# A change to a kernel

A Trainium2 kernel in raw Bass. Each change is traced through the code before it is run; then its result is given, and at the end why.

## The inputs

The reference program's inputs, by name, type and shape:

~~~text
x: float32 [128, 128, 256]
ctx_1024: float32 [128, 128, 256]
mask_1x1xSxS2_ik1: int32 [1, 1, 128, 128]
L0_attn_Wq: float32 [256, 256]
L0_attn_bq: float32 [256]
L0_attn_Wk: float32 [256, 256]
L0_attn_bk: float32 [256]
L0_attn_Wv: float32 [256, 256]
L0_attn_bv: float32 [256]
L0_attn_Wo: float32 [256, 256]
L0_attn_bo: float32 [256]
L0_xattn_wq_w: float32 [256, 256]
L0_xattn_wq_b: float32 [256]
L0_xattn_wk_w: float32 [256, 256]
L0_xattn_wk_b: float32 [256]
L0_xattn_wv_w: float32 [256, 256]
L0_xattn_wv_b: float32 [256]
L0_xattn_wo_w: float32 [256, 256]
L0_xattn_wo_b: float32 [256]
L0_ffn_W_fc: float32 [1024, 256]
L0_ffn_ln_w: float32 [1024]
L0_ffn_ln_b: float32 [1024]
L0_ffn_W_proj: float32 [256, 1024]
~~~

## The kernel

This version passes the check below. Parts that the changes do not touch are left out, as marked.

~~~python
from contextlib import ExitStack
import concourse.bass as bass
from concourse import mybir
F32, F16, BF16, I32 = mybir.dt.float32, mybir.dt.float16, mybir.dt.bfloat16, mybir.dt.int32
ALU = mybir.AluOpType
ACT = mybir.ActivationFunctionType
AX = mybir.AxisListType
P = 128
B, S, D = 128, 128, 256
H = 16
HD = D // H
F = 1024
G = 4
NG = B // G
T = G * S
KT = D // P
FT = F // P
# ... lines 18 to 20 left out
QUADS = H // 4
VW = 32
# ... lines 23 to 29 left out
HI, LO = 0, 1
# ... lines 31 to 53 left out
        self.mhalf = sb("mhalf", [P, G])
# ... lines 55 to 58 left out
        self.cntW = sb("cntW", [P, 1])
        self.mfloor = sb("mfloor", [P, 1])
def allocators(nc, stack, program):
    sb = lambda name, shape, dt=F32: stack.enter_context(nc.sbuf_tensor(name, shape, dt))
    ps = lambda name, shape, dt=F32: stack.enter_context(nc.psum_tensor(name, shape, dt))
    sem = lambda name: program.enter_context(nc.semaphore(name))
    return sb, ps, sem
def wait(engine, sem, count):
    if not isinstance(count, int) or count > 0:
        engine.wait_ge(sem, count)
def decoder_layer_kernel(nc, ins, out):
    x2_dram = nc.dram_tensor("x2_scratch", (B, S, D), F32, kind="Internal").ap()
    with ExitStack() as stack:
        sb, _, _ = allocators(nc, stack, stack)
        sh = Shared(sb)
# ... lines 74 to 76 left out
def setup(nc, program, ins, sh):
    WT, wfcT, wpT, bcol, boB, lnwB, c2B = sh.WT, sh.wfcT, sh.wpT, sh.bcol, sh.boB, sh.lnwB, sh.c2B
    ident, ident16, identb, mhalf = sh.ident, sh.ident16, sh.identb, sh.mhalf
    maskB4, maskBT4, maskcT, cntW, mfloor = sh.maskB4, sh.maskBT4, sh.maskcT, sh.cntW, sh.mfloor
    with ExitStack() as stack:
        sb, ps, sem = allocators(nc, stack, program)
# ... lines 83 to 97 left out
        bank = ps("setup_bank", [P, 8, 512])
# ... lines 99 to 108 left out
        with nc.Block() as block:
# ... lines 110 to 119 left out
            def _(act):
# ... lines 121 to 131 left out
                for n in range(8):
                    act.wait_ge(w_T, n + 1)
                    nc.scalar.activation(WT[:, n, HI], bank[:, n, :].rearrange("p (k o) -> p k o", k=KT),
                                         ACT.Copy, scale=WS).then_inc(w_hi, 1)
            @block.gpsimd
            def _(pool):
# ... lines 138 to 140 left out
                nc.gpsimd.memset(mhalf[:, :], -0.5).then_inc(zeroed, 1)
                nc.gpsimd.memset(sh.eps[:, :], LN_EPS).then_inc(zeroed, 1)
# ... lines 143 to 146 left out
            @block.vector
            def _(dve):
                dve.wait_ge(total_done, 1)
                nc.vector.tensor_scalar(thr[:, :], bank[:, 7, 0:2], 1.0 / (F * D), GAMMA_EPS, ALU.mult, ALU.add).then_inc(gamma_done, 1)
                dve.wait_ge(gamma_done, 1)
                nc.vector.tensor_scalar(nthr[:, :], thr[:, :], -0.5, None, ALU.mult).then_inc(thr_done, 1)
                dve.wait_ge(thr_done, 1)
                nc.vector.tensor_scalar(thr[:, :], thr[:, :], 0.5, None, ALU.mult).then_inc(thr_done, 1)
# ... lines 155 to 157 left out
                for n in range(2):
                    dve.wait_ge(neg_done, n + 1)
                    nc.vector.scalar_tensor_tensor(fnat[:, n], fnat[:, n], thr[:, n:n + 1], neg[:, n],
                                                   ALU.is_gt, ALU.subtract).then_inc(tern_done, 1)
                for n in range(8):
                    dve.wait_ge(w_hi, n + 1)
                    nc.vector.scalar_tensor_tensor(WT[:, n, LO].rearrange("p k o -> p (k o)"), bank[:, n, :], WS,
                                                   WT[:, n, HI].rearrange("p k o -> p (k o)"),
                                                   ALU.mult, ALU.subtract).then_inc(w_lo, 1)
                dve.wait_ge(small_in, 16 * NSMALL)
                nc.vector.tensor_scalar(bcol[:, :, :], bcol[:, :, :], WS, None, ALU.mult).then_inc(scaled, 1)
                for c in range(2 * KT):
                    last = nc.vector.tensor_copy(bvB[:, HI, c], bv_col[:, c:c + 1].broadcast_to([P, P]))
                last.then_inc(bv_split, 1)
                dve.wait_ge(bv_split, 1)
                for c in range(2 * KT):
                    last = nc.vector.tensor_tensor(bvB[:, LO, c], bv_col[:, c:c + 1].broadcast_to([P, P]), bvB[:, HI, c], ALU.subtract)
# ... lines 175 to 178 left out
                for kt in range(KT):
                    dve.wait_ge(f_T, kt + 1)
                    nc.vector.tensor_copy(wfcT[:, kt].rearrange("p (a h) -> p a h", a=2), bank[:, 2 * kt:2 * kt + 2, :]).then_inc(f_out, 1)
                dve.wait_ge(f_T, KT + 1)
                nc.vector.tensor_copy(wpT[:, :, :].rearrange("p (a t) d -> p a (t d)", a=4), bank[:, 4:8, :]).then_inc(f_out, 1)
                nc.vector.tensor_copy(wpT32[:, :, :].rearrange("p (a t) d -> p a (t d)", a=4), bank[:, 4:8, :]).then_inc(f_out, 1)
                dve.wait_ge(c2_mm, 1)
                nc.vector.tensor_copy(c2B[:, :], bank[:, 0, 0:D]).then_inc(c2_done, 1)
                dve.wait_ge(bo_mm, 1)
                nc.vector.scalar_tensor_tensor(boB[:, :, :].rearrange("p n d -> p (n d)"), bank[:, 2, :], 1.0 / WS,
                                               boB[:, :, :].rearrange("p n d -> p (n d)"), ALU.mult, ALU.add).then_inc(bo_done, 1)
# ... lines 190 to 194 left out
                nc.vector.tensor_reduce(cntW[:, :], maskc[:, :], AX.X, ALU.add).then_inc(cnt_done, 1)
                for n in range(4):
                    nc.vector.tensor_scalar(maskB4[:, n], maskc[:, :], NEG, None, ALU.mult)
                dve.wait_ge(cnt_done, 1)
                nc.vector.tensor_scalar(mfloor[:, :], cntW[:, :], 0.0, NEG, ALU.is_le, ALU.mult).then_inc(cnt_done, 1)
                dve.wait_ge(cnt_done, 2)
                nc.vector.tensor_scalar(mfloor[:, :], mfloor[:, :], MASKED * HD ** 0.5 * SHIFT, None, ALU.add).then_inc(cnt_done, 1)
                nc.vector.tensor_scalar(cntW[:, :], cntW[:, :], WS, None, ALU.mult).then_inc(cnt_done, 1)
                dve.wait_ge(m_T, 1)
                nc.vector.tensor_copy(maskcT[:, :], bank[:, 1, 0:S]).then_inc(m_out, 1)
                for n in range(G):
                    nc.vector.tensor_scalar(maskBT4[:, n], bank[:, 1, 0:S], NEG, None, ALU.mult).then_inc(m_out, 1)
            @block.tensor
            def _(pe):
                pe.wait_ge(consts, 3)
                pe.wait_ge(abs_done, 2)
                nc.tensor.matmul(bank[:, 7, 0:2], ones[:, :], asum[:, :], start=True, stop=True).then_inc(total_done, 1)
                pe.wait_ge(gamma_done, 1)
                pe.wait_ge(w_in, 16 * 8)
                for n in range(8):
                    for mt in range(KT):
                        for kt in range(KT):
                            last = nc.tensor.transpose(bank[:, n, kt * D + mt * P:kt * D + (mt + 1) * P],
# ... lines 218 to 223 left out
                for kt in range(KT):
                    for t in range(FT):
                        last = nc.tensor.transpose(bank[:, 2 * kt + t // 4, (t % 4) * P:(t % 4 + 1) * P],
                                                   fc[:, t, kt * P:(kt + 1) * P], ident[:, :])
                    last.then_inc(f_T, 1)
                for t in range(FT):
                    for m in range(KT):
                        o = (t % 2) * D + m * P
                        last = nc.tensor.transpose(bank[:, 4 + t // 2, o:o + P], pj[:, m, t * P:(t + 1) * P], ident[:, :])
# ... lines 233 to 235 left out
                for t in range(FT):
                    last = nc.tensor.matmul(bank[:, 0, 0:D], lnbB[:, t], wpT32[:, t], start=(t == 0), stop=(t == FT - 1))
                last.then_inc(c2_mm, 1)
                pe.wait_ge(bv_split, 2)
                for n, wo in enumerate((SO, XO)):
                    for m, (a, wp) in enumerate(SPLITS):
                        for kt in range(KT):
                            last = nc.tensor.matmul(bank[:, 2, n * D:(n + 1) * D], bvB[:, a, n * KT + kt], WT[:, wo, wp, kt],
                                                    start=(m == 0 and kt == 0), stop=(m == 2 and kt == KT - 1))
                last.then_inc(bo_mm, 1)
                pe.wait_ge(mc_done, 1)
                nc.tensor.transpose(bank[:, 1, 0:S], maskc[:, :], ident[:, :]).then_inc(m_T, 1)
class Chain:
    def __init__(self, name, sb, ps, sem, first_weight):
        n = name
# ... lines 251 to 257 stand in the diff
        self.ve = sb(n + "_ve", [P, G])
        self.rstd = sb(n + "_rstd", [P, G])
        self.xn = sb(n + "_xn", [P, G, D])
        self.xb = sb(n + "_xb", [P, G, D])
        self.xhl = sb(n + "_xhl", [P, 2, KT, T], F16)
        self.qk = sb(n + "_qk", [P, 4, KT, T], F16)
        self.stk = sb(n + "_stk", [P, 2, FT // 2, KT, T], F16)
        self.vals = sb(n + "_vals", [P, G, H, VW])
        self.prob = sb(n + "_prob", [P, 2, 4, T])
        self.oT = self.qk[:, :, :, :].rearrange("p a k t -> p (a k t)").bitcast(F32).rearrange("p (q t) -> p q t", q=QUADS)
        self.mx = sb(n + "_mx", [P, G * H])
        self.negm = sb(n + "_negm", [P, G * H], F16)
        self.negmT = sb(n + "_negmT", [H, T], F16)
        self.rec = sb(n + "_rec", [P, QUADS, G * 4])
        self.att = sb(n + "_att", [P, G, D])
        self.ahl = sb(n + "_ahl", [P, 2, KT, T], F16)
        self.bk = ps(n + "_bk", [P, 4, 512])
# ... lines 275 to 278 left out
        self.var_ready = sem(n + "_var_ready")
        self.rstd_ready = sem(n + "_rstd_ready")
        self.xn_ready = sem(n + "_xn_ready")
        self.xb_ready = sem(n + "_xb_ready")
        self.xT_ready = sem(n + "_xT_ready")
        self.xhi_ready = sem(n + "_xhi_ready")
        self.xlo_ready = sem(n + "_xlo_ready")
        self.qk_mm = sem(n + "_qk_mm")
        self.qk_hi = sem(n + "_qk_hi")
        self.qk_lo = sem(n + "_qk_lo")
        self.v_mm = sem(n + "_v_mm")
        self.v_ready = sem(n + "_v_ready")
# ... lines 291 to 300 left out
        self.o_out = sem(n + "_o_out")
        self.oT_ready = sem(n + "_oT_ready")
        if self.cross:
            self.den_ready = sem("cross_den_ready")
        self.rec_ready = sem(n + "_rec_ready")
        self.ao_ready = sem(n + "_ao_ready")
        self.aT_ready = sem(n + "_aT_ready")
        self.ahi_ready = sem(n + "_ahi_ready")
        self.alo_ready = sem(n + "_alo_ready")
        self.op_mm = sem(n + "_op_mm")
        self.op_out = sem(n + "_op_out")
        self.y_ready = sem(n + "_y_ready")
def attention(nc, program, ins, sh, x2_dram):
    x_groups = ins.x.rearrange("(n b) s d -> n s b d", b=G)
    ctx_groups = ins.ctx.rearrange("(n b) s d -> n s b d", b=G)
    x2_groups = x2_dram.rearrange("(n b) s d -> n s b d", b=G)
    with ExitStack() as stack:
        sb, ps, sem = allocators(nc, stack, program)
        slf = Chain("self", sb, ps, sem, 0)
        crs = Chain("cross", sb, ps, sem, 4)
        cin = sb("ctx_in", [P, G, D])
# ... lines 322 to 331 stand in the diff
        c_loaded, cT_ready, chi_ready, clo_ready = sem("c_loaded"), sem("cT_ready"), sem("chi_ready"), sem("clo_ready")
        earg_ready, ew_ready, ecnt_ready = sem("earg_ready"), sem("ew_ready"), sem("ecnt_ready")
        u_mm, ue_ready, stored = sem("u_mm"), sem("ue_ready"), sem("stored")
        def present(g):
            return g if not isinstance(g, int) or 0 <= g < NG else None
        def step(slot, i):
            slot(crs, slf, present(i - 1), present(i), present(i + 1), present(i))
            slot(slf, crs, present(i + 1), present(i - 1), present(i), present(i + 2))
        def steps(engine, slot):
            for i in range(-2, 2):
                step(slot, i)
            with engine.Fori(2, NG - 2) as i:
                step(slot, i)
            for i in range(NG - 2, NG + 1):
                step(slot, i)
        def out_bank(ch, qd):
            return ch.bk[:, 2, :] if qd == QUADS - 1 else (slf if ch.cross else crs).bk[:, 2 + qd % 2, :]
# ... lines 349 to 356 stand in the diff
                sp.dma_start(ch.stk[to:to + HD, :, j // 2], ch.qk[rows, parts]).then_inc(ch.stacked, 16)
        def sp_slot(sp, y, x, att, tail, proj, norm):
            if proj is not None and present(proj + 1) is not None:
                if x.cross:
                    ctx_group = ctx_groups[proj + 1]
                    sp.wait_ge(cT_ready, proj + 1)
                    sp.dma_start(cin[:, :, :], ctx_group).then_inc(c_loaded, 16)
                else:
                    x_group = x_groups[proj + 1]
# ... lines 366 to 378 stand in the diff
                    wait(pool, stored, 16 * tail)
                else:
                    wait(pool, crs.xb_ready, tail)
                pool.wait_ge(x.op_out, tail + 1)
                y_out = yout if x.cross else crs.src
                nc.gpsimd.tensor_tensor(y_out[:, :, :], x.att[:, :, :], x.xb[:, :, :], ALU.add).then_inc(x.y_ready, 1)
            if proj is not None:
                pool.wait_ge(x.xn_ready, proj + 1)
# ... lines 387 to 428 stand in the diff
                    act.activation(ew[:, :, :].rearrange("p b h -> p (b h)"), earg[:, :], ACT.Exp, scale=HD ** -0.5).then_inc(ew_ready, 1)
                act.wait_ge(y.mT_ready, att + 1)
                wait(act, y.m_in, 32 * att)
                act.activation(y.negmT[:, :], y.bk[0:H, 0, 0:T // 2].bitcast(F16), ACT.Copy).then_inc(y.mT_out, 1)
                act.wait_ge(y.mT_out, att + 1)
                for r in range(2):
# ... lines 435 to 452 stand in the diff
                    act.activation(y.prob[:, qd % 2, n % 4], y.bk[:, n % 4, :], ACT.Exp, scale=EXP_SCALE).then_inc(y.exp_done, 1)
# ... lines 454 to 463 stand in the diff
            dve.wait_ge(ch.s_mm, 8 * g + m + 1)
            o = 2 * (m % 2)
            dve.tensor_reduce(ch.mx[:, 8 * m:8 * m + 8].rearrange("p (j r) -> p r j", r=2),
# ... lines 467 to 488 stand in the diff
                              ALU.mult).then_inc(ch.ao_ready, 1)
        def dve_slot(y, x, att, tail, proj, norm):
            dve = nc.vector
            def maxima(*eights):
                if att is not None:
# ... lines 494 to 525 stand in the diff
                    dve.tensor_scalar(y.negm[:, :], y.mx[:, :], sh.mfloor[:, :], -1.0 / SHIFT, ALU.max, ALU.mult).then_inc(y.negm_ready, 1)
                    dve.wait_ge(y.negm_ready, att + 1)
# ... lines 528 to 540 stand in the diff
            if norm is not None:
                if y.cross:
                    dve.wait_ge(slf.y_ready, norm + 1)
                else:
                    dve.wait_ge(slf.loaded, 16 * norm + 16)
                for b in range(G):
                    dve.bn_stats(y.stats[:, b], y.src[:, b]).then_inc(y.stats_done, 1)
                dve.wait_ge(y.stats_done, 4 * norm + 4)
                dve.memset(held[:, :], 0.0)
                for b in range(G):
                    last = dve.bn_aggr(y.mv[:, b], y.stats[:, b])
                last.then_inc(y.moments, 1)
                dve.wait_ge(y.moments, norm + 1)
                dve.tensor_scalar(y.ve[:, :], y.mv[:, :, 1], LN_EPS, None, ALU.add).then_inc(y.var_ready, 1)
            if norm is not None:
                dve.wait_ge(y.rstd_ready, norm + 1)
                for b in range(G):
                    last = dve.tensor_scalar(y.xn[:, b], y.src[:, b], y.mv[:, b, 0:1], y.rstd[:, b:b + 1],
                                             ALU.subtract, ALU.mult)
                last.then_inc(y.xn_ready, 1)
            if att is not None:
                for qd in range(QUADS - 1):
                    dve.wait_ge(y.pv_done, 4 * att + qd + 1)
                    dve.tensor_copy(y.oT[:, qd], out_bank(y, qd)).then_inc(y.o_out, 1)
                    if qd:
                        dve_normalise(dve, y, att, qd - 1)
                dve_normalise(dve, y, att, QUADS - 2)
        def tile_product(ch, bank, w, tile, moving):
            for n, (a, wp) in enumerate(SPLITS):
                for kt in range(KT):
                    last = nc.tensor.matmul(ch.bk[:, bank, :], sh.WT[:, w, wp, kt, tile * P:(tile + 1) * P], moving[:, a, kt, :],
                                            start=(n == 0 and kt == 0), stop=(n == 2 and kt == KT - 1))
            return last
        def token_product(ch, bank, w, b, tokens):
            for n, (a, wp) in enumerate(SPLITS):
                for kt in range(KT):
                    last = nc.tensor.matmul(ch.bk[:, bank, (b % 2) * D:(b % 2 + 1) * D], tokens[:, a, kt, b * S:(b + 1) * S],
                                            sh.WT[:, w, wp, kt, :], start=(n == 0 and kt == 0), stop=(n == 2 and kt == KT - 1))
            return last
        def turn(ch, bank, src):
            for kt in range(KT):
                for b in range(G):
                    last = nc.tensor.transpose(ch.bk[:, bank + kt, b * S:(b + 1) * S], src[:, b, kt * P:(kt + 1) * P], sh.ident[:, :])
            return last
        def pe_scores(pe, ch, g, m):
            b, eight = divmod(m, 2)
# ... lines 587 to 592 stand in the diff
                for r in range(2):
                    pe.matmul(ch.bk[:, 2 * (m % 2) + r, :], sh.identb[:, :], sh.maskB4[:, :, :], start=True, stop=False, skip_group_check=True)
            for j in range(4):
                for r in range(2):
                    rows = slice(HALF * r, HALF * r + STACK)
                    last = pe.matmul(ch.bk[:, 2 * (m % 2) + r, j * S:(j + 1) * S], ch.stk[rows, 0, j, eight, b * S:(b + 1) * S],
                                     ch.stk[rows, 1, j, eight, b * S:(b + 1) * S], start=not ch.cross, stop=True, skip_group_check=True)
            last.then_inc(ch.s_mm, 1)
        def pe_shifted(pe, ch, g, n):
            if n == 0:
# ... lines 603 to 607 left out
            if ch.cross:
                pe.matmul(ch.bk[:, n % 4, :], sh.identb[:, :], sh.maskBT4[:, :, :], start=True, stop=False, skip_group_check=True)
            rows = slice(HALF * (n % 2), HALF * (n % 2 + 1))
            for b in range(G):
                last = pe.matmul(ch.bk[:, n % 4, b * S:(b + 1) * S], ch.stk[rows, 1, n // 2 % 4, n // 8, b * S:(b + 1) * S],
                                 ch.stk[rows, 0, n // 2 % 4, n // 8, b * S:(b + 1) * S], start=not ch.cross, stop=True, skip_group_check=True)
            last.then_inc(ch.st_mm, 1)
        def pe_values(pe, ch, g, qd):
            pe.wait_ge(ch.exp_done, 16 * g + 4 * qd + 4)
            if qd == 2:
                pe.wait_ge(ch.o_out, 4 * g + 1)
            for b in range(G):
                for jq in range(4):
                    last = pe.matmul(out_bank(ch, qd)[32 * jq:32 * jq + VW, b * S:(b + 1) * S], ch.vals[:, b, 4 * qd + jq, :],
                                     ch.prob[:, qd % 2, jq, b * S:(b + 1) * S], start=True, stop=True, skip_group_check=True)
            last.then_inc(ch.pv_done, 1)
        def pe_turn_outputs(pe, ch, g, qd):
            pe.wait_ge(ch.o_out, 4 * g + qd + 1)
            for b in range(G):
                last = pe.transpose(turned_bank(ch, qd)[:, b * S:(b + 1) * S], ch.oT[:, qd, b * S:(b + 1) * S], sh.ident[:, :])
            last.then_inc(ch.oT_ready, 1)
        def pe_slot(y, x, att, tail, proj, norm):
            pe = nc.tensor
            other = chl if x.cross else x.xhl
            def scores(*eights):
                if att is not None:
                    for m in eights:
# ... lines 635 to 689 stand in the diff
            if att is not None:
                pe.wait_ge(y.negm_ready, att + 1)
                for b in range(G):
# ... lines 693 to 701 stand in the diff
                tiles(2, 3)
            if att is not None and y.cross:
                for b in range(G):
                    last = pe.matmul(y.bk[:, 2 + b // 2, (b % 2) * D:(b % 2 + 1) * D], sh.maskcT[:, :],
# ... lines 706 to 721 stand in the diff
                            pe.wait_ge(x.v_ready, 2 * proj + 2)
                        if tail is not None:
                            pe.wait_ge(x.op_out, tail + 1)
                    if qd > 0:
                        pe_values(pe, y, att, qd - 1)
                    if qd > 1:
                        pe_turn_outputs(pe, y, att, qd - 2)
                pe_turn_outputs(pe, y, att, QUADS - 2)
                pe_values(pe, y, att, QUADS - 1)
                pe.wait_ge(y.ao_ready, 4 * att + 2)
        with nc.Block() as block:
            @block.sync
            def _(sp):
                sp.dma_start(slf.src[:, :, :], x_groups[0]).then_inc(slf.loaded, 16)
                sp.dma_start(cin[:, :, :], ctx_groups[0]).then_inc(c_loaded, 16)
# ... lines 737 to 739 left out
            @block.gpsimd
            def _(pool):
                for ch in (slf, crs):
                    nc.gpsimd.memset(ch.vals[:, :, :, :], 0.0).then_inc(primed, 1)
# ... lines 744 to 750 left out
                for ch in (slf, crs):
                    nc.gpsimd.memset(ch.vals[:, :, :, HD:HD + 1], WS).then_inc(primed, 1)
                steps(pool, lambda *a: pool_slot(pool, *a))
            @block.scalar
# ... lines 755 to 757 left out
            @block.vector
            def _(dve):
                steps(dve, dve_slot)
            @block.tensor
            def _(pe):
                steps(pe, pe_slot)
def ffn(nc, program, sh, x2_dram, out):
# ... lines 765 to 768 left out
    with ExitStack() as stack:
        sb, ps, sem = allocators(nc, stack, program)
        src = sb("ffn_src", [P, 2, G, D])
        stats = sb("ffn_stats", [P, G, 6])
        mv = sb("ffn_mv", [P, G, 2])
        ve = sb("ffn_ve", [P, G])
        rstd = sb("ffn_rstd", [P, G])
        nmr = sb("ffn_nmr", [P, G])
        xn = sb("ffn_xn", [P, G, D])
        xc = sb("ffn_xc", [P, 2, G, D])
        xhl = sb("ffn_xhl", [P, 2, 2, KT, 2 * S], F16)
# ... lines 780 to 785 left out
        chl = sb("chl", [P, 2, 2, FT, S], F16)
        yn = sb("yn", [P, 2, D])
        y = sb("ffn_y", [P, 2, G, D])
# ... lines 789 to 796 left out
        moments, var_ready, rstd_ready = sem("ffn_moments"), sem("ffn_var_ready"), sem("ffn_rstd_ready")
        nmr_ready, xn_ready, xc_ready = sem("ffn_nmr_ready"), sem("ffn_xn_ready"), sem("ffn_xc_ready")
        xT_ready, xhi_ready, xlo_ready = sem("ffn_xT_ready"), sem("ffn_xhi_ready"), sem("ffn_xlo_ready")
        h_mm, hid_ready, hstats_done, hmv_ready = sem("h_mm"), sem("hid_ready"), sem("hstats_done"), sem("hmv_ready")
        hve_ready, hrstd_ready = sem("hve_ready"), sem("hrstd_ready")
        cen_ready, cenT_ready, chi_ready, clo_ready = sem("cen_ready"), sem("cenT_ready"), sem("cenhi_ready"), sem("cenlo_ready")
# ... lines 803 to 823 left out
        def pool_body(i):
            pool = nc.gpsimd
            for u in range(BODY):
                k, c = BODY * i + u, u % G
                half, n = 1 - u // G, 2 * i + u // G + 1
                if c == 0 and here(4 * n):
                    pool.wait_ge(moments, n + 1)
                    pool.tensor_tensor(ve[:, :], mv[:, :, 1], sh.eps[:, :], ALU.add).then_inc(var_ready, 1)
                    pool.wait_ge(var_ready, n + 1)
                    wait(pool, xn_ready, 2 * n)
                    pool.tensor_tensor(rstd[:, :], ve[:, :], sh.mhalf[:, :], ALU.pow).then_inc(rstd_ready, 1)
                if c == 0 and here(k):
                    pool.wait_ge(xn_ready, 2 * n)
                    wait(pool, y_ready, 4 * n - 8)
                    pool.tensor_tensor(xc[:, 1 - half], src[:, 1 - half], sh.c2B[:, :].unsqueeze(1).broadcast_to([P, G, D]),
                                       ALU.add).then_inc(xc_ready, 1)
                if here(k - 1):
                    v = (u - 1) % BODY
                    pool.wait_ge(hmv_ready, k)
                    pool.tensor_tensor(hve[:, v:v + 1], hmv[:, v, 1:2], sh.eps[:, 0:1], ALU.add).then_inc(hve_ready, 1)
                    pool.wait_ge(hve_ready, k)
                    pool.tensor_tensor(hrstd[:, v:v + 1], hve[:, v:v + 1], sh.mhalf[:, 0:1], ALU.pow).then_inc(hrstd_ready, 1)
                if here(k - 2):
                    h, b = (u - 2) % BODY // G, (u - 2) % G
                    if b == 0:
                        m = 2 * i + (u - 2) // G
                        pool.wait_ge(xc_ready, m + 1)
                        wait(pool, stored[h], 16 * (i + (u - 2) // BODY))
                    pool.wait_ge(yn_ready, k - 1)
                    pool.tensor_tensor(y[:, h, b], yn[:, u % 2], xc[:, h, b], ALU.add).then_inc(y_ready, 1)
        def act_body(i):
            act = nc.scalar
            for u in range(BODY):
# ... lines 857 to 861 left out
                if here(k - 1):
                    act.wait_ge(cenT_ready, k)
                    act.activation(chl[:, (u - 1) % 2, HI].rearrange("p (a t) s -> p a (t s)", a=2), cbk[:, :, :], ACT.Copy).then_inc(chi_ready, 1)
                if u % 2 == 0 and here(k + 2):
                    act.wait_ge(xT_ready, pair + 2)
                    act.activation(xhl[:, (u // 2 + 1) % 2, HI], xbk[:, :, :], ACT.Copy).then_inc(xhi_ready, 1)
                if here(k - 2):
# ... lines 869 to 871 left out
                    wait(act, y_ready, k - 3)
                    act.activation(yn[:, u % 2], ybk[:, 0:D], ACT.Copy, scale=hrstd[:, v:v + 1]).then_inc(yn_ready, 1)
                if c % 2 and here(4 * n):
# ... lines 875 to 878 left out
                    last.then_inc(xn_ready, 1)
        def dve_body(i):
            dve = nc.vector
            for u in range(BODY):
# ... lines 883 to 890 left out
                if c == 1 and here(4 * n):
                    dve.wait_ge(rstd_ready, n + 1)
                    dve.scalar_tensor_tensor(nmr[:, :], mv[:, :, 0], -1.0, rstd[:, :], ALU.mult, ALU.mult).then_inc(nmr_ready, 1)
                if here(k):
# ... lines 895 to 902 left out
                    dve.scalar_tensor_tensor(cen[:, u % 2], hid[:, u % 2], hmv[:, u, 0:1], sh.lnwB[:, :],
                                             ALU.subtract, ALU.mult).then_inc(cen_ready, 1)
                if here(k - 1):
                    dve.wait_ge(chi_ready, k)
                    dve.tensor_tensor(chl[:, (u - 1) % 2, LO].rearrange("p (a t) s -> p a (t s)", a=2), cbk[:, :, :],
                                      chl[:, (u - 1) % 2, HI].rearrange("p (a t) s -> p a (t s)", a=2), ALU.subtract).then_inc(clo_ready, 1)
                if u % 2 == 0 and here(k + 2):
                    dve.wait_ge(xhi_ready, pair + 2)
                    r = (u // 2 + 1) % 2
                    dve.tensor_tensor(xhl[:, r, LO], xbk[:, :, :], xhl[:, r, HI], ALU.subtract).then_inc(xlo_ready, 1)
# ... lines 913 to 917 left out
        def pe_body(i):
            pe = nc.tensor
            for u in range(BODY):
                k, pair = BODY * i + u, BODY // 2 * i + u // 2
                if here(k):
                    if u % 2 == 0:
                        pe.wait_ge(xlo_ready, pair + 1)
# ... lines 925 to 931 left out
                if here(k - 1):
                    pe.wait_ge(cen_ready, k)
                    wait(pe, clo_ready, k - 1)
# ... lines 935 to 937 left out
                if u % 2 == 0 and here(k + 2):
                    pe.wait_ge(xn_ready, pair + 2)
# ... lines 940 to 943 left out
                    last.then_inc(xT_ready, 1)
                if here(k - 2):
                    pe.wait_ge(clo_ready, k - 1)
                    wait(pe, yn_ready, k - 2)
# ... lines 948 to 990 left out
~~~

## The check

Each version is built for the chip and then run in the instruction-level simulator with its race detector on. The run must end, and the outputs must be finite and agree with the reference within bounds. A version can fail by a data race, a semaphore race, a deadlock, NaN or inf, wrong values, a read of memory that it has not written, or a refusal by the build. The simulator fills memory that was never written with NaN and refuses most reads of bytes that still belong to an earlier tile. The race detector takes semaphore waits and drains, with what follows from them, as order. Queue order serves between TensorE's matmuls and transposes, except in the row-tile case below; on another engine it does not order a compute instruction's write after an earlier compute instruction's read, whatever the distance. It also counts as data races, when nothing orders them, two engines on one PSUM bank and 32-partition quadrant, reads included; two matmuls from different row tiles of one tiling mode into one bank and quadrant; and two Pool instructions in which different Q7 cores both read or both write the same 16 partitions, the cores being counted from each operand's start partition. A wait on an engine's compute instruction covers its earlier compute instructions. Most reads of SBUF or PSUM bytes last written under another tensor's name are refused, padding included.

## Change 1, to the kernel above

~~~diff
--- before.py
+++ after.py
@@ -251,7 +251,8 @@
         self.cross = name == "cross"
         self.wq, self.wk, self.wv, self.wo = range(first_weight, first_weight + 4)
         self.which = 1 if self.cross else 0
-        self.order = (2, 3, 0, 1) if self.cross else (0, 1, 2, 3)
+        self.qv = 2 if self.cross else 0
+        self.ko = 0 if self.cross else 2
         self.src = sb(n + "_src", [P, G, D])
         self.stats = sb(n + "_stats", [P, G, 6])
         self.mv = sb(n + "_mv", [P, G, 2])
@@ -322,10 +323,8 @@
         chl = sb("ctx_hl", [P, 2, KT, T], F16)
         earg = sb("earg", [P, G * H])
         ew = sb("ew", [P, G, H])
-        ecnt = sb("ecnt", [P, G, H])
-        ue = sb("ue", [P, G, D])
-        nsum = sb("nsum", [P, QUADS, G, 4 * HD])
-        dsum = sb("dsum", [P, QUADS, G * 4])
+        ue = sb("ue", [P, G, H, HD + 1])
+        total = sb("total", [P, QUADS, G, 4, HD + 1])
         yout = sb("yout", [P, G, D])
         held = sb("held_wait", [P, 1])
         primed = sem("primed")
@@ -349,8 +348,7 @@
         def turned_bank(ch, qd):
             return ch.bk[:, 1, :] if qd == QUADS - 1 else (slf if ch.cross else crs).bk[:, (0, 1, 3)[qd], :]
         def stack_rows(sp, ch, g, block):
-            parts, done, count = ((slice(1, 3), ch.qk_hi, 4), (slice(0, 3, 2), ch.qk_lo, 4 if ch.cross else 2),
-                                  (slice(1, 4, 2), ch.qk_lo, 2 if ch.cross else 4))[block]
+            parts, done, count = ((slice(1, 3), ch.qk_hi, 4), (slice(0, 3, 2), ch.qk_lo, 2), (slice(1, 4, 2), ch.qk_lo, 4))[block]
             sp.wait_ge(done, 4 * g + count)
             for j in range(FT):
                 rows, to = slice(HD * j, HD * j + HD), HALF * (j % 2) + HD * block
@@ -366,13 +364,20 @@
                     sp.wait_ge(slf.xb_ready, proj + 1)
                     sp.dma_start(slf.src[:, :, :], x_group).then_inc(slf.loaded, 16)
             if proj is not None:
-                for block in (0, 2, 1) if x.cross else (0, 1, 2):
+                for block in range(3):
                     stack_rows(sp, x, proj, block)
             if x.cross and tail is not None:
                 x2_group = x2_groups[tail]
                 sp.wait_ge(crs.y_ready, tail + 1)
                 sp.dma_start(x2_group, yout[:, :, :]).then_inc(stored, 16)
         def pool_slot(pool, y, x, att, tail, proj, norm):
+            def deviations():
+                if norm is not None:
+                    pool.wait_ge(y.var_ready, norm + 1)
+                    wait(pool, y.xn_ready, norm)
+                    nc.gpsimd.tensor_tensor(y.rstd[:, :], y.ve[:, :], sh.mhalf[:, :], ALU.pow).then_inc(y.rstd_ready, 1)
+            if x.cross:
+                deviations()
             if tail is not None:
                 pool.wait_ge(x.xb_ready, tail + 1)
                 if x.cross:
@@ -387,42 +392,46 @@
                 wait(pool, x.y_ready, proj)
                 nc.gpsimd.tensor_tensor(x.xb[:, :, :], x.src[:, :, :], sh.boB[:, x.which:x.which + 1, :].broadcast_to([P, G, D]),
                                         ALU.add).then_inc(x.xb_ready, 1)
-            if norm is not None:
-                pool.wait_ge(y.var_ready, norm + 1)
-                wait(pool, y.xn_ready, norm)
-                nc.gpsimd.tensor_tensor(y.rstd[:, :], y.ve[:, :], sh.mhalf[:, :], ALU.pow).then_inc(y.rstd_ready, 1)
-        def act_qk(act, ch, g, turn):
-            n = ch.order[turn]
-            act.wait_ge(ch.qk_mm, 4 * g + turn + 1)
-            if turn == 0:
+            if not x.cross:
+                deviations()
+        def qk_bank(ch, n):
+            return ch.bk[:, (ch.ko if n > 1 else ch.qv) + n % 2, :]
+        def act_qk(act, ch, g, n):
+            act.wait_ge(ch.qk_mm, 4 * g + n + 1)
+            if n == 0:
                 wait(act, ch.stacked, 16 * STACK_DMAS * g)
-            act.activation(ch.qk[:, 1 + n // 2, n % 2], ch.bk[:, n, :], ACT.Identity,
+            act.activation(ch.qk[:, 1 + n // 2, n % 2], qk_bank(ch, n), ACT.Identity,
                            bias=sh.bcol[:, 2 * ch.which + n // 2, n % 2:n % 2 + 1]).then_inc(ch.qk_hi, 1)
         def act_slot(y, x, att, tail, proj, norm):
             act = nc.scalar
+            def hi(turned, hl, bank, hi_ready, g):
+                if g is not None:
+                    act.wait_ge(turned, g + 1)
+                    act.activation(hl[:, HI], x.bk[:, bank:bank + 2, :], ACT.Copy).then_inc(hi_ready, 1)
+            def tiles(*some):
+                if proj is not None:
+                    for n in some:
+                        act_qk(act, x, proj, n)
+            def values_out():
+                if proj is not None:
+                    for n in range(2):
+                        act.wait_ge(x.v_mm, 2 * proj + n + 1)
+                        act.activation(x.vals[:, 2 * n:2 * n + 2, :, 0:HD].rearrange("p b h d -> p (b h) d"),
+                                       x.bk[:, x.qv + n, :].rearrange("p (a d) -> p a d", d=HD), ACT.Copy).then_inc(x.v_ready, 1)
             def products_out():
                 if tail is not None:
                     act.wait_ge(x.op_mm, tail + 1)
-                    act.activation(x.att[:, :, :].rearrange("p b d -> p (b d)"), x.bk[:, 2:4, :].rearrange("p a d -> p (a d)"),
+                    act.activation(x.att[:, :, :].rearrange("p b d -> p (b d)"), x.bk[:, x.ko:x.ko + 2, :].rearrange("p a d -> p (a d)"),
                                    ACT.Copy, scale=1.0 / WS).then_inc(x.op_out, 1)
-            if proj is not None and x.cross:
-                act.wait_ge(cT_ready, proj + 1)
-                act.activation(chl[:, HI], x.bk[:, 2:4, :], ACT.Copy).then_inc(chi_ready, 1)
-            if tail is not None:
-                act.wait_ge(x.aT_ready, tail + 1)
-                act.activation(x.ahl[:, HI], x.bk[:, 0:2, :], ACT.Copy).then_inc(x.ahi_ready, 1)
-            if proj is not None:
-                if x.cross:
-                    act_qk(act, x, proj, 0)
-                act.wait_ge(x.xT_ready, proj + 1)
-                act.activation(x.xhl[:, HI], x.bk[:, 0:2, :], ACT.Copy).then_inc(x.xhi_ready, 1)
-                if x.cross:
-                    act_qk(act, x, proj, 1)
-            if not x.cross:
+            if x.cross:
+                hi(x.xT_ready, x.xhl, x.qv, x.xhi_ready, proj)
+                hi(cT_ready, chl, x.ko, chi_ready, proj)
+                tiles(0, 1, 2, 3)
+            else:
+                hi(x.aT_ready, x.ahl, 0, x.ahi_ready, tail)
+                hi(x.xT_ready, x.xhl, x.qv, x.xhi_ready, proj)
                 products_out()
-            if proj is not None:
-                for turn in (2, 3) if x.cross else (0, 1):
-                    act_qk(act, x, proj, turn)
+                tiles(0, 1)
             if att is not None:
                 if y.cross:
                     act.wait_ge(earg_ready, att + 1)
@@ -435,18 +444,18 @@
                     act.dma_start(y.stk[HALF * r + STACK:HALF * (r + 1), 0].rearrange("p a k t -> p (a k) t"),
                                   y.negmT[:, :].unsqueeze(1).broadcast_to([H, PAIRS, T])).then_inc(y.m_in, 16)
             if x.cross:
-                products_out()
-            if proj is not None:
-                if not x.cross:
-                    for turn in (2, 3):
-                        act_qk(act, x, proj, turn)
-                for n in range(2):
-                    act.wait_ge(x.v_mm, 2 * proj + n + 1)
-                    act.activation(x.vals[:, 2 * n:2 * n + 2, :, 0:HD].rearrange("p b h d -> p (b h) d"),
-                                   x.bk[:, n, :].rearrange("p (a d) -> p a d", d=HD), ACT.Copy).then_inc(x.v_ready, 1)
+                values_out()
+                hi(x.aT_ready, x.ahl, 0, x.ahi_ready, tail)
+                if att is None:
+                    products_out()
+            else:
+                tiles(2, 3)
+                values_out()
             if att is not None:
                 for n in range(H):
                     qd = n // 4
+                    if n == 4 and x.cross:
+                        products_out()
                     if n % 4 == 0 and qd > 1:
                         act.wait_ge(y.pv_done, 4 * att + qd - 1)
                     act.wait_ge(y.st_mm, 16 * att + n + 1)
@@ -454,10 +463,9 @@
                 act.wait_ge(y.pv_done, 4 * att + QUADS)
                 act.wait_ge(y.o_out, 4 * att + QUADS - 1)
                 act.activation(y.oT[:, QUADS - 1], out_bank(y, QUADS - 1), ACT.Copy).then_inc(y.o_out, 1)
-        def dve_qk(dve, ch, g, turn):
-            n = ch.order[turn]
-            dve.wait_ge(ch.qk_hi, 4 * g + turn + 1)
-            dve.scalar_tensor_tensor(ch.qk[:, 3 * (n // 2), n % 2], ch.bk[:, n, :],
+        def dve_qk(dve, ch, g, n):
+            dve.wait_ge(ch.qk_hi, 4 * g + n + 1)
+            dve.scalar_tensor_tensor(ch.qk[:, 3 * (n // 2), n % 2], qk_bank(ch, n),
                                      sh.bcol[:, 2 * ch.which + n // 2, n % 2:n % 2 + 1],
                                      ch.qk[:, 1 + n // 2, n % 2], ALU.add, ALU.subtract).then_inc(ch.qk_lo, 1)
         def dve_max(dve, ch, g, m):
@@ -467,22 +475,18 @@
                               ch.bk[:, o:o + 2, :].rearrange("p r (j k) -> p r j k", j=4), AX.X, ALU.max).then_inc(ch.max_done, 1)
         def dve_normalise(dve, ch, g, qd):
             dve.wait_ge(ch.oT_ready, 4 * g + qd + 1)
-            bank = turned_bank(ch, qd)
-            o = bank.rearrange("p (b h c) -> p b h c", b=G, h=4)
-            num, den = o[:, :, :, 0:HD], bank[:, HD::VW]
+            o = turned_bank(ch, qd).rearrange("p (b h c) -> p b h c", b=G, h=4)[:, :, :, 0:HD + 1]
             if qd == 0:
                 wait(dve, ch.y_ready, g)
             if ch.cross:
                 if qd == 0:
                     dve.wait_ge(ue_ready, 2 * g + 2)
                     dve.wait_ge(ecnt_ready, g + 1)
-                summed = nsum[:, qd].rearrange("p b (h d) -> p b h d", d=HD)
-                dve.tensor_tensor(summed, num, ue[:, :, qd * 4 * HD:(qd + 1) * 4 * HD].rearrange("p b (h d) -> p b h d", d=HD), ALU.add)
-                dve.tensor_tensor(dsum[:, qd].rearrange("p (b h) -> p b h", b=G), o[:, :, :, HD],
-                                  ecnt[:, :, 4 * qd:4 * qd + 4], ALU.add).then_inc(ch.den_ready, 1)
+                dve.tensor_tensor(total[:, qd], o, ue[:, :, 4 * qd:4 * qd + 4, :], ALU.add).then_inc(ch.den_ready, 1)
                 dve.wait_ge(ch.den_ready, 4 * g + qd + 1)
-                num, den = summed, dsum[:, qd]
-            dve.reciprocal(ch.rec[:, qd], den).then_inc(ch.rec_ready, 1)
+                o = total[:, qd]
+            num, den = o[:, :, :, 0:HD], o[:, :, :, HD]
+            dve.reciprocal(ch.rec[:, qd].rearrange("p (b h) -> p b h", b=G), den).then_inc(ch.rec_ready, 1)
             dve.wait_ge(ch.rec_ready, 4 * g + qd + 1)
             dve.tensor_tensor(ch.att[:, :, qd * 4 * HD:(qd + 1) * 4 * HD].rearrange("p b (h d) -> p b h d", d=HD), num,
                               ch.rec[:, qd].rearrange("p (b h) -> p b h", b=G).unsqueeze(3).broadcast_to([P, G, 4, HD]),
@@ -494,32 +498,32 @@
                     for m in eights:
                         dve_max(dve, y, att, m)
             def lo(hi_ready, hl, bank, lo_ready, g):
-                dve.wait_ge(hi_ready, g + 1)
-                dve.tensor_tensor(hl[:, LO], x.bk[:, bank:bank + 2, :], hl[:, HI], ALU.subtract).then_inc(lo_ready, 1)
-            def tiles(*turns):
+                if g is not None:
+                    dve.wait_ge(hi_ready, g + 1)
+                    dve.tensor_tensor(hl[:, LO], x.bk[:, bank:bank + 2, :], hl[:, HI], ALU.subtract).then_inc(lo_ready, 1)
+            def tiles(*some):
                 if proj is not None:
-                    for turn in turns:
-                        dve_qk(dve, x, proj, turn)
+                    for n in some:
+                        dve_qk(dve, x, proj, n)
             maxima(0)
             if tail is not None:
                 dve_normalise(dve, x, tail, QUADS - 1)
-            if proj is not None and x.cross:
-                lo(chi_ready, chl, 2, clo_ready, proj)
-            maxima(1, 2)
-            if tail is not None:
+            maxima(1)
+            if x.cross:
+                lo(x.xhi_ready, x.xhl, x.qv, x.xlo_ready, proj)
+                maxima(2)
+                lo(chi_ready, chl, x.ko, clo_ready, proj)
+                maxima(3)
+                tiles(0)
+                maxima(4)
+                tiles(1)
+                maxima(5, 6, 7)
+            else:
+                maxima(2)
                 lo(x.ahi_ready, x.ahl, 0, x.alo_ready, tail)
-            maxima(3)
-            if x.cross:
-                tiles(0)
-            maxima(4)
-            if proj is not None:
-                lo(x.xhi_ready, x.xhl, 0, x.xlo_ready, proj)
-            if x.cross:
-                tiles(1)
-            maxima(5)
-            if x.cross:
-                tiles(2)
-            maxima(6, 7)
+                maxima(3, 4)
+                lo(x.xhi_ready, x.xhl, x.qv, x.xlo_ready, proj)
+                maxima(5, 6, 7)
             if att is not None:
                 dve.wait_ge(y.max_done, 8 * att + 8)
                 if y.cross:
@@ -528,13 +532,17 @@
                     dve.tensor_scalar(earg[:, :], y.negm[:, :], 0.0, MASKED * HD ** 0.5, ALU.min, ALU.add).then_inc(earg_ready, 1)
                 else:
                     dve.tensor_scalar(y.negm[:, :], y.mx[:, :], -1.0 / SHIFT, None, ALU.mult).then_inc(y.negm_ready, 1)
-            tiles(*((3,) if x.cross else (0, 1, 2, 3)))
+            if x.cross:
+                tiles(2, 3)
+                lo(x.ahi_ready, x.ahl, 0, x.alo_ready, tail)
+            else:
+                tiles(0, 1, 2, 3)
             if att is not None and y.cross:
                 dve.wait_ge(ew_ready, att + 1)
-                dve.tensor_scalar(ecnt[:, :, :], ew[:, :, :], sh.cntW[:, :], None, ALU.mult).then_inc(ecnt_ready, 1)
+                dve.tensor_scalar(ue[:, :, :, HD], ew[:, :, :], sh.cntW[:, :], None, ALU.mult).then_inc(ecnt_ready, 1)
                 for n in range(2):
                     dve.wait_ge(u_mm, 2 * att + n + 1)
-                    dve.tensor_tensor(ue[:, 2 * n:2 * n + 2].rearrange("p b (h d) -> p (b h) d", d=HD),
+                    dve.tensor_tensor(ue[:, 2 * n:2 * n + 2, :, 0:HD].rearrange("p b h d -> p (b h) d"),
                                       y.bk[:, 2 + n, :].rearrange("p (a d) -> p a d", d=HD),
                                       ew[:, 2 * n:2 * n + 2].rearrange("p b h -> p (b h)").unsqueeze(2).broadcast_to([P, 2 * H, HD]),
                                       ALU.mult).then_inc(ue_ready, 1)
@@ -587,6 +595,7 @@
             if m == 0:
                 pe.wait_ge(ch.stacked, 16 * STACK_DMAS * (g + 1))
                 pe.wait_ge(ch.v_ready, 2 * g + 2)
+                wait(pe, ch.op_out, g)
             if m > 1:
                 pe.wait_ge(ch.max_done, 8 * g + m - 1)
             if ch.cross:
@@ -635,55 +644,75 @@
                         if m == 1 and tail is not None:
                             pe.wait_ge(x.ao_ready, 4 * tail + 3)
                         pe_scores(pe, y, att, m)
-            def tiles(*turns):
+            def tiles(*some):
                 if proj is not None:
-                    for turn in turns:
-                        n = x.order[turn]
-                        tile_product(x, n, (x.wq, x.wk)[n // 2], n % 2, other if n > 1 else x.xhl).then_inc(x.qk_mm, 1)
+                    for n in some:
+                        tile_product(x, (x.ko if n > 1 else x.qv) + n % 2, (x.wq, x.wk)[n // 2], n % 2,
+                                     other if n > 1 else x.xhl).then_inc(x.qk_mm, 1)
+            def values(*halves):
+                if proj is not None:
+                    for n in halves:
+                        pe.wait_ge(x.qk_lo, 4 * proj + n + 1)
+                        for b in (2 * n, 2 * n + 1):
+                            last = token_product(x, x.qv + n, x.wv, b, other)
+                        last.then_inc(x.v_mm, 1)
             def products(*batches):
                 if tail is not None:
                     for b in batches:
-                        last = token_product(x, 2 + b // 2, x.wo, b, x.ahl)
+                        last = token_product(x, x.ko + b // 2, x.wo, b, x.ahl)
                         if b == G - 1:
                             last.then_inc(x.op_mm, 1)
+            def late_products():
+                if tail is not None:
+                    pe.wait_ge(x.alo_ready, tail + 1)
+                products(0, 1, 2, 3)
+            def turn_input():
+                pe.wait_ge(x.xn_ready, proj + 1)
+                turn(x, x.qv, x.xn).then_inc(x.xT_ready, 1)
             scores(0, 1)
-            if proj is not None and x.cross:
-                pe.wait_ge(c_loaded, 16 * proj + 16)
-                if tail is not None:
-                    pe.wait_ge(x.o_out, 4 * tail + 4)
-                turn(x, 2, cin).then_inc(cT_ready, 1)
             if tail is not None:
                 pe_turn_outputs(pe, x, tail, QUADS - 1)
-            scores(2)
-            if tail is not None:
-                pe.wait_ge(x.ao_ready, 4 * tail + 4)
-                turn(x, 0, x.att).then_inc(x.aT_ready, 1)
-            scores(3)
-            if proj is not None and x.cross:
-                pe.wait_ge(clo_ready, proj + 1)
+            if x.cross:
+                if proj is not None:
+                    turn_input()
+                scores(2)
+                if proj is not None:
+                    pe.wait_ge(c_loaded, 16 * proj + 16)
+                    if tail is not None:
+                        pe.wait_ge(x.ao_ready, 4 * tail + 4)
+                    turn(x, x.ko, cin).then_inc(cT_ready, 1)
+                scores(3)
+                if proj is not None:
+                    pe.wait_ge(x.xlo_ready, proj + 1)
                 tiles(0)
-            scores(4)
-            if proj is not None:
-                pe.wait_ge(x.xn_ready, proj + 1)
+                scores(4)
+                tiles(1)
+                scores(5)
+                if proj is not None:
+                    pe.wait_ge(clo_ready, proj + 1)
+                tiles(2)
+                scores(6)
+                tiles(3)
+                scores(7)
+                values(0)
+            else:
+                scores(2)
+                if tail is not None:
+                    pe.wait_ge(x.ao_ready, 4 * tail + 4)
+                    turn(x, 0, x.att).then_inc(x.aT_ready, 1)
+                scores(3, 4)
+                if proj is not None:
+                    if tail is not None:
+                        pe.wait_ge(x.alo_ready, tail + 1)
+                    turn_input()
+                scores(5)
                 if tail is not None:
                     pe.wait_ge(x.alo_ready, tail + 1)
-                turn(x, 0, x.xn).then_inc(x.xT_ready, 1)
-            if x.cross:
-                tiles(1)
-            scores(5)
-            if tail is not None:
-                pe.wait_ge(x.alo_ready, tail + 1)
-            if not x.cross:
                 products(0, 1)
                 scores(6)
                 products(2, 3)
-            if proj is not None:
-                pe.wait_ge(x.xlo_ready, proj + 1)
-            if x.cross:
-                tiles(2)
-                scores(6, 7)
-                tiles(3)
-            else:
+                if proj is not None:
+                    pe.wait_ge(x.xlo_ready, proj + 1)
                 tiles(0)
                 scores(7)
                 tiles(1)
@@ -693,9 +722,14 @@
                     last = pe.transpose(y.bk[0:H, 0, b * S // 2:(b + 1) * S // 2].bitcast(F16), y.negm[:, b * H:(b + 1) * H], sh.ident16[:, :])
                 last.then_inc(y.mT_ready, 1)
             if x.cross:
-                if proj is not None:
-                    pe.wait_ge(x.qk_lo, 4 * proj + 2)
-                products(0, 1, 2, 3)
+                values(1)
+                if tail is not None:
+                    pe.wait_ge(x.ao_ready, 4 * tail + 4)
+                    if proj is not None:
+                        pe.wait_ge(x.qk_lo, 4 * proj + 4)
+                    turn(x, 0, x.att).then_inc(x.aT_ready, 1)
+                if att is None:
+                    late_products()
             else:
                 if tail is not None:
                     pe.wait_ge(x.op_out, tail + 1)
@@ -706,16 +740,14 @@
                                      y.vals[:, b, :, 0:HD], start=True, stop=True)
                     if b % 2:
                         last.then_inc(u_mm, 1)
-            if proj is not None:
-                for n in range(2):
-                    pe.wait_ge(x.qk_lo, 4 * proj + x.order.index(n) + 1)
-                    for b in (2 * n, 2 * n + 1):
-                        last = token_product(x, n, x.wv, b, other)
-                    last.then_inc(x.v_mm, 1)
+            if not x.cross:
+                values(0, 1)
             if att is not None:
                 for qd in range(QUADS):
                     for n in range(4 * qd, 4 * qd + 4):
                         pe_shifted(pe, y, att, n)
+                    if qd == 0 and x.cross:
+                        late_products()
                     if qd == 1:
                         if proj is not None:
                             pe.wait_ge(x.qk_lo, 4 * proj + 4)
~~~

### Trace

1. Hunks in order.
 - Chain: `order` goes; `qv`/`ko` are 2/0 for cross and 0/2 for self.
 - Buffers: `ecnt`, `nsum`, `dsum` go; `ue` becomes [P,4,16,17]; `total` [P,4,4,4,17] is new.
 - `stack_rows` and SP: counts and block order are unified.
 - Pool: `deviations()` runs first in a cross slot, last otherwise.
 - ACT: `qk_bank`, `hi`, `tiles`, `values_out`; cross `products_out` moves to `n == 4`.
 - DVE: `dve_qk`, `dve_normalise` on `total`, new order of `lo`/`maxima`/`tiles`.
 - PE: `op_out` wait in `pe_scores`, reordered slots, `late_products`.

2. Slot arguments. Slot A(i) is y=crs att i-1, x=slf tail i, proj i+1, norm crs i. Slot B(i) is y=slf att i+1, x=crs tail i-1, proj i, norm slf i+2. In B the banks crs.bk hold: xT 2,3; cT 0,1; q tiles 2,3; k tiles 0,1; values 2,3; aT 0,1; products 0,1. Slf outputs go to crs.bk 2,3,2 and are turned into crs.bk 0,1,3.

3. Space and shapes. Old `ue`+`ecnt` is 4096+256 bytes per partition, new `ue` is 4·16·17·4 = 4352. Old `nsum`+`dsum` is 4096+256, `total` is 4·4·4·17·4 = 4352. There is no growth. `total[:, qd]`, `o` and `ue[:, :, 4qd:4qd+4, :]` are all [P,4,4,17], with one PSUM input, which VectorE takes. The `p (b h) d` merge of `ue` works: b step 272 = 16·17. `rec` viewed as [P,4,4] matches `den`.

4. Are all bytes of `ue` written before `total` reads them? Column 16 comes from `ue[:, :, :, HD]` with `ecnt_ready`, columns 0 to 15 from the two `ue_ready` writes. `dve_normalise` waits `ue_ready` 2g+2 and `ecnt_ready` g+1 at qd 0. Rewriting `ue` for the next group follows the wait on `den_ready` 4g+4, made after the last read. Rewriting `total` follows `y_ready` ≥ g, which descends from `op_out`, the PE wait `ao_ready` 4·tail+4 and so from the last read. Both directions are ordered.

5. Stacking, cross. Parts are 0 = q lo, 1 = q hi, 2 = k hi, 3 = k lo. Tiles now run 0,1,2,3. Block 0 waits `qk_hi` 4g+4; block 1 needs q lo, `qk_lo` 4g+2, with k hi covered by block 0; block 2 needs `qk_lo` 4g+4. All match.

6. `turn_input` in B(i), middle trip i=5, writes crs.bk 2,3 without an `alo_ready` wait. Who read them last? Bank 2 held crs output qd 3; `pe_turn_outputs(x, tail, 3)` just before waits `o_out` 4·4+4 = 20. Bank 3 was read by the exp of n=15; `pe_values` qd 3 waited `exp_done` 16·4+16. At i=0 tail is None; bank 3 held slf turned qd 2 of att 0, read by DVE. A(0) PE has `x.ao_ready, 4 * tail + 4` = 4 before turning `att`, so that read is over.

7. `turn(x, x.ko, cin)` writes banks 0,1. Bank 1 held turned qd 3 of the tail, read by DVE; `ao_ready` 4·tail+4 precedes it. Tiles 0,1 overwrite xT after `xlo_ready`; tiles 2,3 overwrite cT after `clo_ready`. Values n overwrites bank 2+n after `qk_lo` 4·proj+n+1, the count for tile n. They read `chl`, already covered by `clo_ready`. The turn of `att` into 0,1 waits `qk_lo` 4·proj+4. Products into the same 0,1 wait `alo_ready`. Each reuse has its wait.

8. Next, slf outputs into crs.bk. At qd 1 PE waits `qk_lo` 4·proj+4, `v_ready` 2·proj+2 and `op_out` tail+1 before `pe_values(0)`, and turned outputs start at qd 2. If att is None (B(31)), `late_products` and `products_out` run at once; A(32) scores wait `v_ready` 64 and the added `op_out` ≥ 31, which tail 30 supplies. Slf in B(i) asks `op_out` ≥ i+1, supplied by A(i) tail i.

9. Does B deadlock? PE: s0, s1, turn outputs, xT, s2 (max 1), cT (`ao` from the normalise after maxima 0), s3 (max 2), `xlo` (DVE lo after maxima 1, ACT first action), tile 0, s4 (max 3, after that lo), tile 1, s5 (max 4, after the chl lo), `clo`, tile 2, s6 (max 5, after DVE tile 0; ACT tile 0 needs `qk_mm` 1, issued), tile 3, s7 (max 6, after DVE tile 1), values 0. Each wait points to something earlier.

10. Rest of B: the negm transpose needs maxima 7, then PE values 1, then `qk_lo` +4 (DVE tiles 2,3; ACT does them before `mT_ready`), aT. ACT: `negmT`, DMA, values out, `hi(aT)`, exps 0 to 3, `products_out`. PE issues shifted 0 to 3, then `late_products`, then shifted 4 on. DVE `lo(ahi)` precedes its norm part. Could ACT wait for `op_mm` while PE waits for exp 4? PE has issued the products before shifted 4, so no. Lines 603 to 607 are left out, but shifted 0 to 3 precede the products on both engines.

11. Pool. In B `deviations()` comes first: slf `var_ready` needs slf.src i+2, loaded after slf `xb_ready` i+2 from A(i), earlier on Pool. DVE waits `rstd_ready` before the slf `pv_done` work, and Pool's later `op_out` wait depends on nothing after itself. In A, y is produced first, then xb, then crs deviations, which suits DVE waiting `slf.y_ready`. DVE qd 0 in A(i+1) waits crs `y_ready` ≥ i, produced in B(i). No cycle.

12. Slot A. PE s3, s4 need max 2, 3; DVE does maxima 2 before lo(ahi). s5 needs maxima 3, s6 maxima 4, s7 maxima 5, which follows lo(xhi); xT is turned before s5. ACT order aT, xT, products, tiles 0,1 matches PE. Banks are as before for self.

13. SBUF reuse. `oT` aliases `qk`: crs oT quad 3 is read by the PE turn before tile 0, and ACT writes `qk` after `qk_mm`. The Trainium skill states that matmuls complete in program order. `xhl`, `chl` and `ahl` HI are rewritten after transposes that PE issued after their last matmuls. `att` is overwritten by `products_out` after `op_mm`, later than the turn that reads it. `cin` is reloaded after `cT_ready`.

14. Weighing. No fault was met in any step. The riskiest new access is the cross products into banks 0,1, drained at `n == 4` and followed by turned outputs and the next scores; `pe.wait_ge(x.op_out, tail + 1)` at qd 1 and `wait(pe, ch.op_out, g)` close it. The forecast is a pass, with the remaining doubt in unseen lines.

Verdict before the run: it passes the check (chance of passing: 86 in 100).

### Result

The version passed the check.

## Why change 1 passed

A near version failed with a data race:

~~~text
PsumBankConflict: PSUM bank conflict (core 0): PE WRITE(cross_bk) and the earlier Activation READ(cross_bk) both use PSUM bank 4, partitions 0-31, and nothing orders them: the earlier instruction is Activation instruction #1913 and engine PE is only synchronized with Activation instructions through #1912.
Prior Instruction I-1502 : ACT Activation wait:S[cross_op_mm]>=31 out=[dt.float32@cross_att_set:[[1024, 128], [1, 1024]]] in=[dt.float32@cross_bk_set:[[2048, 128], [1, 1024]], 0, 0.125, 0] func=ActivationFunctionType.Copy  update:S[cross_op_out]++1
[cut]
~~~

From that version to this one (the hunks that bear on the fault; 7 others are left out):

~~~diff
--- before.py
+++ after.py
@@ -445,7 +445,8 @@
                                   y.negmT[:, :].unsqueeze(1).broadcast_to([H, PAIRS, T])).then_inc(y.m_in, 16)
             if x.cross:
+                values_out()
                 hi(x.aT_ready, x.ahl, 0, x.ahi_ready, tail)
-                values_out()
-                products_out()
+                if att is None:
+                    products_out()
             else:
                 tiles(2, 3)
@@ -593,4 +596,5 @@
                 pe.wait_ge(ch.stacked, 16 * STACK_DMAS * (g + 1))
                 pe.wait_ge(ch.v_ready, 2 * g + 2)
+                wait(pe, ch.op_out, g)
             if m > 1:
                 pe.wait_ge(ch.max_done, 8 * g + m - 1)
~~~

The weakest place is the tail of the pipeline, where cross products now use crs banks 0 and 1. In the last slots with a cross tail, slf `att` is None, so the `pe.wait_ge(x.op_out, tail + 1)` at qd 1 never runs. Slot B(31) has tail 30: ACT does `values_out()`, `hi(...)`, then `products_out()`. In A(32), `pe_scores` for crs group 31 writes crs bank 0 at once. Its wait `ch.v_ready, 2 * g + 2` = 64 covers ACT only through `values_out()`, or earlier work, not the later copy.

The added `wait(pe, ch.op_out, g)` asks for 31, which the copy for tail 30 supplies.

The near version lacks that line and also ran `products_out()` after `values_out()`. Its message names `wait:S[cross_op_mm]>=31` reading `cross_bk`, instruction #1913, with PE synchronized only through #1912, on bank 4. Bank 4 is likely crs bank 0, with `self_bk` taking banks 0 to 3; the PE instruction is likely that first score matmul.

In the kernel before the change, `products_out()` stood before `values_out()`, so `v_ready` covered it. The deciding rule comes from the check and the message: two engines on one bank and quadrant need an order. The Trainium skill's PSUM page describes the same collision on the chip.

The trace in hindsight. Step 8 decided it: it took B(31) with `att` None, recounted `v_ready` 64 and `op_out` ≥ 31, and named tail 30 as the supplier. It did not say that `v_ready` alone leaves the copy uncovered, which the near run shows. Step 14 names the same line as one of two closers. 

Step 10 touched left-out lines inside `pe_shifted` and said so. The pass settles, for the simulator, that doubt and the deadlock doubts of steps 9 to 12. It settles nothing about a chip; not run there.

To carry over. When a PSUM evacuation moves behind the instruction whose semaphore guards the next reuse of its banks, recheck that reuse in the drain slots, where a `None` argument removes the other wait.
